# A change to a kernel

A Trainium2 kernel in raw Bass. Each change is traced through the code before it is run; then its result is given, and at the end why.

## The inputs

The reference program's inputs, by name, type and shape:

~~~text
x: float32 [1024, 512]
src: int32 [17408]
dst: int32 [17408]
L0_gnn_W_rel1: float32 [512, 512]
L0_gnn_b_rel1: float32 [512]
L0_gnn_W_root1: float32 [512, 512]
L0_gnn_W_lin1: float32 [512, 512]
L0_gnn_b_lin1: float32 [512]
L0_gnn_W_rel2: float32 [512, 512]
L0_gnn_b_rel2: float32 [512]
L0_gnn_W_root2: float32 [512, 512]
L0_gnn_W_lin2: float32 [512, 512]
L0_gnn_b_lin2: float32 [512]
L0_mix_ln1_s: float32 [2, 512]
L0_mix_ln1_b: float32 [2, 512]
L0_mix_Wq: float32 [2, 512, 512]
L0_mix_bq: float32 [2, 512]
L0_mix_Wk: float32 [2, 512, 512]
L0_mix_bk: float32 [2, 512]
L0_mix_Wv: float32 [2, 512, 512]
L0_mix_bv: float32 [2, 512]
L0_mix_Wo: float32 [2, 512, 512]
L0_mix_bo: float32 [2, 512]
L0_mix_proj: float32 [2, 256, 64]
L0_mix_ln2_s: float32 [2, 512]
L0_mix_ln2_b: float32 [2, 512]
L0_mix_W1: float32 [2, 512, 2048]
L0_mix_b1: float32 [2, 2048]
L0_mix_W2: float32 [2, 2048, 512]
L0_mix_b2: float32 [2, 512]
L0_ffn_router_w: float32 [512, 8]
L0_ffn_w1: float32 [8, 512, 32]
L0_ffn_b1: float32 [8, 32]
L0_ffn_w2: float32 [8, 32, 512]
L0_ffn_b2: float32 [8, 512]
L0_ffn_gamma: float32 [8, 512]
L0_ffn_beta: float32 [8, 512]
~~~

## The kernel

This version passes the check below. Parts that the changes do not touch are left out, as marked.

~~~python
import concourse.bass as bass
from concourse import mybir
from contextlib import ExitStack
N, D, P = 1024, 512, 128
NT, KT = N // P, D // P
H = 2
NH, DH, M = 8, 64, 256
MT = M // P
E_TOT = 2 * 8192 + 1024
EC = E_TOT // P
WIN, NW = 64, N // 64
FIXED, LOOPED = 8, 2
# ... lines 13 to 17 left out
EPS_LN, EPS_MOE, EPS_K = 1e-5, 1e-6, 1e-4
DN = float(DH) ** -0.25
SLOTS, PIECES = 4, 2
MIX_SLOTS = 4 + 2 * FC
# ... lines 22 to 42 left out
FFN_ORDER = [("f", 0), ("f", 1), ("g", 0), ("f", 2), ("g", 1), ("f", 3), ("g", 2), ("g", 3)]
# ... lines 44 to 130 left out
SLOT_OF = {"q": 0, "v": 1, "k": 2, "o": 3} | {name: n % SLOTS for n, name in enumerate(FFN_ORDER)}
# ... lines 132 to 155 left out
def build(nc, x, ends_c, wstream, cols, rows, projt, gcols, b1col, small, w2, ident_c, headmask_c,
          repl_c, iota_c, group_c, window_c, iota8_c, high_c, xt_d, adj_d, out):
    ctx = ExitStack()
    with ctx:
        sem = lambda name: ctx.enter_context(nc.semaphore(name))
        sb = lambda name, shape, dt=f32: ctx.enter_context(nc.sbuf_tensor(name, shape, dt))
# ... lines 162 to 171 left out
        stats = sb("stats", [P, NT, 6])
        mv = sb("mv", [P, 2 * NT, 2])
        vare = sb("vare", [P, 2 * NT])
        rstd_x = sb("rstd_x", [P, NT])
        shift_x = sb("shift_x", [P, NT])
        rstd = sb("rstd", [P, 2 * NT])
        nhalf = sb("nhalf", [P, 2 * NT])
# ... lines 179 to 195 left out
        KB = 1024
        offs, top = {}, (nc.sbuf_base + 31) // 32 * 32
        for name, size in [("slots", 64 * KB), ("stage", 8 * KB), ("xm", 16 * KB), ("ht", 32 * KB), ("q", 16 * KB),
                           ("k", 16 * KB), ("v", 16 * KB + 256), ("nat", 16 * KB), ("work", 8 * KB), ("rows", 6 * KB + 32),
# ... lines 200 to 205 left out
        Whi = at("w_hi", [P, SLOTS, KT, 512], f32r, "slots")
        Wlo = at("w_lo", [P, SLOTS, KT, 512], f32r, "slots", 32 * KB)
        stage = at("stage", [P, 2, 1024], f32, "stage")
        Xm = at("xm", [P, NT, D], f32, "xm")
        hT = at("ht_hi", [P, KT, N], f32r, "ht"), at("ht_lo", [P, KT, N], f32r, "ht", 16 * KB)
# ... lines 211 to 213 left out
        nat = at("nat", [P, NT, D], f32, "nat")
        nat1 = at("nat1", [P, NT, D], f32, "k")
# ... lines 216 to 219 left out
        expk = [at(f"expk{n}", [P, 2, NT, M], f32, region) for n, region in enumerate(("nat", "ht"))]
# ... lines 221 to 228 left out
        xt_lo = at("xt_lo", [P, KT, N], f32r, "nat")
# ... lines 230 to 250 left out
        xfT = [tuple(w[:, 0, :, :] for w in (Whi, Wlo)), tuple(t[:, :, 512:1024] for t in hT)]
        h1 = at("h1", [P, 2, H, 2, 512], f32r, "q")
        small_sb = at("small_sb", [3 * SET, 2, D], f32, "stage")
        w2_sb = at("w2_sb", [P, 2, D], f32, "stage", 4 * KB)
        w2_r = at("w2_hi", [P, 2, D], f32r, "stage"), at("w2_lo", [P, 2, D], f32r, "stage", 4 * KB)
# ... lines 256 to 273 left out
        hotT = at("hot_t", [3 * SET, N], f32r, "nat")
        hot = at("hot", [P, NT, 3 * SET], f32, "hots", 8 * KB)
        logit2 = at("logit2", [P, NT, 2 * EXP], f32, "nat", 7 * KB)
        logit_t = at("logit_t", [2 * EXP, N], f32, "nat", 8 * KB)
        zz = [at(f"z{q}", [P, HALF_NT, D], f32, "slots", 16 * KB + 32 * KB * q) for q in range(2)]
        weighted = [at(f"weighted{n}", [P, 2, D], f32, region, skip * KB)
                    for n, (region, skip) in enumerate((("slots", 8), ("slots", 12), ("nat", 12), ("work", 4)))]
        psA = ctx.enter_context(nc.psum_tensor("ps_a", [P, BANKS, 512], f32))
        psV = ctx.enter_context(nc.psum_tensor("ps_v", [P, BANKS, 512], f32))
        a_full, a_empty = sem("a_full"), sem("a_empty")
# ... lines 284 to 290 stand in the diff
        w_split = sem("w_split")
        staged, split = sem("staged"), sem("split")
        sq_high, sq_split, sq_summed, mask_ready = sem("sq_high"), sem("sq_split"), sem("sq_summed"), sem("mask_ready")
        sq_ready, hi_ready, proj_split = sem("sq_ready"), sem("hi_ready"), sem("proj_split")
        normed = sem("normed")
        var_ready, eps_added, rstd_ready = sem("var_ready"), sem("eps_added"), sem("rstd_ready")
        kmax_ready, kall_ready, kbias_ready = sem("kmax_ready"), sem("kall_ready"), sem("kbias_ready")
        expk_done, vsum_added = sem("expk_done"), sem("vsum_added")
        qbias_ready = sem("qbias_ready")
        rows_used, row_added, x_added, o_high = sem("rows_used"), sem("row_added"), sem("x_added"), sem("o_high")
        v_chain = sem("v_chain")
        p_chain = sem("p_chain")
        hot_ready = sem("hot_ready")
        span_ready, span_all, bounds_ready = sem("span_ready"), sem("span_all"), sem("bounds_ready")
        more_ready = [sem(f"more_ready{w}") for w in range(NW)]
        more_used = [sem(f"more_used{w}") for w in range(NW)]
        most_ready, most_all, most_loaded = sem("most_ready"), sem("most_all"), sem("most_loaded")
        adj_stored, adj_in = [sem("adj_stored0"), sem("adj_stored1")], [sem("adj_in0"), sem("adj_in1")]
        gate_in, gate_exp = sem("gate_in"), sem("gate_exp")
        hots_ready, stored = sem("hots_ready"), sem("stored")
        rows_in, small_in, small_ready = sem("rows_in"), sem("small_in"), sem("small_ready")
        w2_ready, h1_high, h1_split = sem("w2_ready"), sem("h1_high"), sem("h1_split")
        turn_high, squared = sem("turn_high"), sem("squared")
        square_eps, square_root, scale_ready = sem("square_eps"), sem("square_root"), sem("scale_ready")
        pair_summed, summed, last_added, last_summed = (sem(s) for s in ("pair_summed", "summed", "last_added", "last_summed"))
        w_high, high, p_high = sem("w_high"), sem("high"), sem("p_high")
        held = sem("held")
        stats_done, x_normed, nkall_done = sem("stats_done"), sem("x_normed"), sem("nkall_done")
        qmax_done, rden_done, ends_done = sem("qmax_done"), sem("rden_done"), sem("ends_done")
        XT = H * KT
# ... lines 321 to 336 left out
        def nodes(t):
            return slice(t * P, (t + 1) * P)
        def half(h):
            return slice(h * 512, (h + 1) * 512)
# ... lines 341 to 348 left out
            return psV[:, (TV + TAIL_V[name]) % BANKS, :] if name in TAIL_V else psA[:, (TA + TAIL_A[name]) % BANKS, :]
        def scale_empty(name):
            return v_empty if name in TAIL_V else a_empty
        def taken_v(engine, *name):
            engine.wait_ge(v_empty, done(TV + TAIL_V[name]))
        block = ctx.enter_context(nc.Block())
# ... lines 355 to 361 stand in the diff
                sp.dma_start(stage[:, j, :], wstream[0, j]).then_inc(w_in[j], 16)
            sp.dma_start(ends_i[:], ends_c).then_inc(ends_in, 16)
            sp.dma_start(group_no[:], group_c.partition_broadcast(P)).then_inc(ends_in, 16)
            sp.dma_start(headmask[:], headmask_c).then_inc(consts_in, 16)
            sp.dma_start(gcol_sb[:], gcols).then_inc(consts_in, 16)
            sp.dma_start(b1_sb[:], b1col).then_inc(consts_in, 16)
            sp.dma_start(window_no[:], window_c).then_inc(ends_in, 16)
            sp.dma_start(iota8[:], iota8_c).then_inc(consts_in, 16)
            sp.dma_start(high_rows[:], high_c).then_inc(consts_in, 16)
            def load(s):
                for j in range(PIECES):
                    sp.wait_ge(w_split, s * PIECES + (j - 1))
                    sp.dma_start(stage[:, j, :], wstream[s, j]).then_inc(w_in[j], 16)
            load(1)
            load(2)
            sp.wait_ge(a_empty, done(A_JOBS[0][XT_ORDER[-1]]))
            for n in range(2):
                sp.dma_start(xt_d[0, :, 2 * n:2 * n + 2, :], xt_hi[n][:].bitcast(f32)).then_inc(xt_stored, 16)
            sp.dma_start(xt_d[1], xt_lo[:].bitcast(f32)).then_inc(xt_stored, 16)
            with sp.Fori(3, N_SLOTS) as s:
                load(s)
            sp.wait_ge(w_split, N_SLOTS * PIECES)
            sp.dma_start(small_sb[:], small).then_inc(small_in, 16)
            sp.dma_start(w2_sb[:], w2).then_inc(small_in, 16)
            sp.dma_start(repl[:], repl_c).then_inc(small_in, 16)
            for t in range(NT):
                sp.wait_ge(*((summed, t + 1) if t < NT - 1 else (last_summed, 1)))
                sp.dma_start(out[t * P:(t + 1) * P, :], Xm[:, t, :]).then_inc(stored, 16)
            sp.wait_ge(stored, 16 * NT)
        @block.tensor
        def _(pe):
            def mm3(ps, left, right, first, last):
                nc.tensor.matmul(ps, left[0], right[0], start=first, stop=False)
                nc.tensor.matmul(ps, left[0], right[1], start=False, stop=False)
                return nc.tensor.matmul(ps, left[1], right[0], start=False, stop=last)
            def part(tensors, k, columns):
                return tensors[0][:, k, columns], tensors[1][:, k, columns]
            def weight(slot, k, columns=slice(0, 512)):
                return Whi[:, slot, k, columns], Wlo[:, slot, k, columns]
# ... lines 401 to 406 left out
            def turn(ps, sources, full):
                for n, source in enumerate(sources):
                    last = nc.tensor.transpose(ps[:, nodes(n)], source, ident[:])
                last.then_inc(full, 1)
            def into_t(w, right, m, h, ps):
# ... lines 412 to 419 stand in the diff
                return lambda k, columns=slice(0, 512): weight(n, k, columns)
            pe.wait_ge(ident_in, 16)
            def mix_layer(L):
                MIX_A, a0, v0, s0 = A_JOBS[L], A_OFF[L], L * NV, L * NS
                def bank(ring, name):
                    return bank_a(MIX_A[name], a0) if ring == "a" else bank_v(MIX_V[name], v0)
# ... lines 426 to 429 left out
                def weight_slot(name):
                    pe.wait_ge(w_split, L * (MIX_SLOTS * PIECES) + (MIX_W[L][name] + 1) * PIECES)
                    return slot_of(SLOT_OF[name])
                def need_split(name):
                    pe.wait_ge(split, s0 + done(MIX_SPLIT[name]))
                def turn_normed(name):
                    which, h, k = name
                    source = nat1 if which == "n1" else nat
                    pe.wait_ge(normed, L * NORM_MIX + (NT * (which == "n2") + 4 * (h + 1)))
                    turn(bank("a", name), [source[:, 4 * h + n, nodes(k)] for n in range(4)], a_full)
                def turn_next_layer():
                    a1 = A_OFF[L + 1]
                    pe.wait_ge(normed, (L + 1) * NORM_MIX + 4)
                    for name in N1_ORDER[:KT]:
                        turn(bank_a(A_JOBS[L + 1][name], a1), [nat1[:, n, nodes(name[2])] for n in range(4)], a_full)
                def turn_residual(h):
                    pe.wait_ge(x_normed, 4 * (h + 1))
                    for k in range(KT):
                        turn(bank("a", ("xt", h, k)), [Xm[:, 4 * h + i, nodes(k)] for i in range(4)], a_full)
                def sum_squares(n):
                    _, m, h = QK_ORDER[n]
                    quarter = n // KT
                    if m == 0:
                        bank("v", ("norm", quarter))
# ... lines 454 to 458 left out
                    last.then_inc(*((v_full, 1) if m == KT - 1 else (sq_summed, 1)))
                def turn_norms(quarter):
                    ps = bank("v", ("turned", quarter))
# ... lines 462 to 466 left out
                    last.then_inc(v_full, 1)
                def scores(source, pair, s, banks, full):
                    for n in range(2):
                        for part_, i in ((0, 0), (0, 1), (1, 0)):
                            for j in range(2):
                                head = slice(DH * j, DH * (j + 1))
# ... lines 473 to 477 left out
                def score_queries(g):
                    pair, s = divmod(g, NT // 2)
                    if s == 0:
                        written_a(("q", pair, H - 1))
                    scores(qS, pair, s, [bank("a", ("ddq", g, j)) for j in range(2)], a_full)
                def ddk(pair, tiles=range(NT // 2)):
                    for s in tiles:
                        scores(kS, pair, s, [bank("v", ("ddk", pair, s, j)) for j in range(2)], v_full)
                def count_window(block):
# ... lines 487 to 490 left out
                    ps = bank("a", ("win", n))
# ... lines 492 to 497 left out
                        for i in range(LOOPED):
                            last = nc.tensor.matmul(ps, more_low[:, i, :], more_key[:, i, :], start=False, stop=False)
                        last.then_inc(more_used[w], LOOPED)
                    nc.tensor.matmul(ps, hot_low[:, FIXED - 1, :], hot_key[:, FIXED - 1, :], start=False,
                                     stop=True).then_inc(a_full, 1)
# ... lines 503 to 510 stand in the diff
                        for name in N1_ORDER[KT:]:
                            turn_normed(name)
                    if L == 0 and t in (4, 6):
                        turn_residual(t // 2 - 2)
                if L == 0:
                    pe.wait_ge(mask_ready, 1)
                for i, name in enumerate(QK_ORDER):
                    which, m, h = name
                    slot = weight_slot(which)
                    into_t(slot, hT, m, h, bank("a", name)).then_inc(a_full, 1)
# ... lines 521 to 532 left out
                for what, g in attention_order():
# ... lines 534 to 541 left out
                    elif what == "tr":
                        for j in range(2):
                            written_a(("ddq", g, j))
                            turn(bank("a", ("tr", g, j)), [work[:, j, M * n + m * P:M * n + (m + 1) * P]
                                                           for m in range(MT) for n in range(2)], a_full)
                    else:
                        for j in range(2):
                            ps = bank("v", (what, g, j))
                            if what == "ctx":
# ... lines 551 to 560 left out
                                last.then_inc(v_full, 1)
                            else:
# ... lines 563 to 571 left out
                                last.then_inc(v_full, 1)
                written_v(("at", STEPS - 1, 1))
                for h in range(H):
                    for k in range(KT):
                        turn(bank("a", ("o", h, k)), [V[:, 4 * h + n, k, 1:1 + P] for n in range(4)], a_full)
                slot = weight_slot("o")
                for t in range(NT):
                    written_a(("o", t // 4, KT - 1))
                    into_nat(slot, hT, t, bank("v", ("wo", t))).then_inc(v_full, 1)
# ... lines 581 to 583 left out
                for kind, c in FFN_ORDER:
                    slot = weight_slot((kind, c))
                    if kind == "f":
                        for name in by_halves(("f", c)) if c else F0_ORDER[KT:]:
                            if name[0] == "n2":
                                turn_normed(name)
                                continue
                            _, _, m, h = name
                            need_split(("n2", h, KT - 1))
                            into_t(slot, hT, m, h, bank("a", name)).then_inc(a_full, 1)
                            count_window(name)
                    else:
                        need_split(("f", c, KT - 1, H - 1))
                        for t in range(NT):
                            into_nat(slot, fT[c % 2], t, bank("v", ("g", c, t))).then_inc(v_full, 1)
# ... lines 599 to 604 left out
            pe.wait_ge(w_split, (W_GNN + 1) * PIECES)
            for t in range(NT):
                into_nat(slot_of(0), hT, t, bank_v(GV + t)).then_inc(v_full, 1)
            def turn_experts_input(h):
                pe.wait_ge(normed, NORM_M + HALF_NT * (h + 1))
# ... lines 610 to 613 left out
            def lin(t):
# ... lines 615 to 620 left out
                last.then_inc(v_full, 1)
# ... lines 622 to 636 left out
            def turn_logits(h):
# ... lines 638 to 642 left out
                last.then_inc(v_full, 1)
# ... lines 644 to 660 left out
            def second_layer(q, t):
# ... lines 662 to 667 left out
                last.then_inc(v_full, 1)
# ... lines 669 to 674 left out
            for L in range(LAYERS):
# ... lines 676 to 705 left out
                pe.wait_ge(w_split, w0 + (W_GNN + 2) * PIECES)
                for m in range(KT):
                    conv(0, m)
                if L < LAYERS - 1:
                    for m in range(KT):
                        conv(1, m)
                    pe.wait_ge(w_split, w0 + (W_GNN + 3) * PIECES)
                    for h in range(H):
                        pe.wait_ge(split, L * 16 + done(SP_G + KT * (h + 1) - 1))
                        for m in range(KT):
                            into_t(slot_of(2), hT, m, h, bank_a(GA + 8 + h * KT + m, L * 16)).then_inc(a_full, 1)
                    pe.wait_ge(w_split, (W_GNN + GNN_SLOTS + 1) * PIECES)
                    for t in range(NT):
                        if t % 4 == 0:
                            pe.wait_ge(split, L * 16 + done(SP_G + 11 + t))
                        into_nat(slot_of(0), hT, t, bank_v(GV + NT + t, L * NT)).then_inc(v_full, 1)
            conv(1, 0)
            pe.wait_ge(w_split, N_SLOTS * PIECES)
# ... lines 724 to 769 left out
                second_layer(0, t)
                if t == NT - 1:
                    pick_scales(NT - 2)
                second_layer(1, t)
            pick_scales(NT - 1)
        @block.scalar
# ... lines 776 to 782 stand in the diff
                act.wait_ge(split, base_s + free(n))
                if own_wait:
                    hold(act)
                nc.scalar.activation(work[:, n % 4, :], psA[:, i % BANKS, :], func, **how).then_inc(a_empty, 1)
            def load_proj(L):
                act.dma_start(proj_sb[:], projt[L]).then_inc(par_in, 16)
            def load_rows(L):
                act.dma_start(rows_sb[:], rows[L].partition_broadcast(P)).then_inc(rows_in, 16)
            def high_weight(s, slot):
                for j in range(PIECES):
# ... lines 793 to 799 stand in the diff
                MIX_A, a0, s0, v0 = A_JOBS[L], A_OFF[L], L * NS, L * NV
                act.wait_ge(col_in, L * 16 + 16)
                def out(name, func, **how):
                    evacuate(MIX_A[name], MIX_SPLIT[name], a0, s0, func, **how)
                def column(n):
                    return col_sb[:, n:n + 1]
                for name in N1_ORDER if L == 0 else N1_ORDER[KT:]:
# ... lines 807 to 812 stand in the diff
                            nc.scalar.activation(Xm[:, t, :], nat[:, t, :], ACT.Identity, scale=rstd_x[:, t:t + 1],
                                                 bias=shift_x[:, t:t + 1]).then_inc(x_normed, 1)
                if L == 0:
                    for name in XT_ORDER:
                        _, h, k = name
                        act.wait_ge(a_full, a0 + (MIX_A[name] + 1))
# ... lines 819 to 827 left out
                for n, name in enumerate(QK_ORDER):
# ... lines 829 to 832 left out
                    if n >= 2:
                        if (n - 1) % KT:
                            act.wait_ge(sq_summed, L * 12 + (n - 1 - (n - 1) // KT))
                        else:
                            act.wait_ge(v_full, v0 + (MIX_V[("norm", (n - 2) // KT)] + 1))
# ... lines 838 to 843 left out
                def take_turned(g):
                    for j in range(2):
                        i = MIX_A[("tr", g, j)]
                        act.wait_ge(a_full, a0 + (i + 1))
                        if g:
                            act.wait_ge(v_full, v0 + (MIX_V[("at", g - 1, j)] + 1))
# ... lines 850 to 871 left out
                for h in range(H):
                    for k in range(KT):
                        i = MIX_A[("o", h, k)]
                        act.wait_ge(a_full, a0 + (i + 1))
                        nc.scalar.activation(hT[0][:, k, half(h)], psA[:, i % BANKS, :], ACT.Copy).then_inc(o_high, 1)
# ... lines 877 to 887 left out
                def high_part(block):
# ... lines 889 to 892 left out
                    act.wait_ge(*((a_full, a0 + (MIX_A[user] + 1)) if ring == "a" else (v_full, v0 + (MIX_V[user] + 1))))
                    act.wait_ge(w_in[j], s * 16 + 16)
                    hold(act)
                    nc.scalar.activation(Whi[:, slot_number(n), 2 * j:2 * j + 2, :].rearrange("p a b -> p (a b)"),
                                         stage[:, j, :], ACT.Copy).then_inc(w_high, 1)
# ... lines 898 to 909 left out
                for name in ffn_sequence():
                    if name[0] == "g":
                        if name == ("g", FC - 1, 0) and L < LAYERS - 1:
                            act.wait_ge(a_empty, A_OFF[L] + done(MIX_A[("f", FC - 1, KT - 1, H - 1)]))
# ... lines 914 to 920 left out
                    else:
                        out(name, ACT.Gelu_apprx_tanh, bias=column(24 + 4 * name[1] + name[2]))
                        high_part(name)
                        if L == LAYERS - 1 and name == ("f", FC - 1, KT - 1, H - 1):
                            act.wait_ge(xt_stored, 48)
                            for i in range(2):
                                act.dma_start(hT[i][:].bitcast(f32), xt_d[i]).then_inc(xt_in, 16)
# ... lines 928 to 933 left out
            act.wait_ge(v_full, V_BASE - NT)
# ... lines 935 to 938 left out
            act.wait_ge(v_full, V_BASE)
            for t in range(NT):
                act.dma_start(x_again[t // 4][:, t % 4, :], x[t * P:(t + 1) * P, :]).then_inc(again_in, 16)
            for n in range(H * KT):
                evacuate(GA + n, SP_G + n, 0, 0, ACT.Identity, True, bias=gbias(0, n % KT))
            for n in range(H * KT):
# ... lines 945 to 957 left out
            def raise_gates(h):
                act.wait_ge(gate_in, h + 1)
                tiles = slice(HALF_NT * h, HALF_NT * (h + 1))
# ... lines 961 to 972 left out
            def square(t):
                for q in range(2):
                    taken_v(act, "z", q, t)
                    n = 2 * t + q
                    column = slice(n, n + 1)
# ... lines 978 to 1004 left out
        def _(pool):
            nc.gpsimd.memset(nhalf[:], -0.5).then_inc(p_chain, 1)
# ... lines 1007 to 1011 left out
            def low_weight(s, slot):
                for j in range(PIECES):
                    whole = slice(2 * j, 2 * j + 2)
                    hi, lo = (w[:, slot, whole, :].rearrange("p a b -> p (a b)") for w in (Whi, Wlo))
                    pool.wait_ge(w_high, s * PIECES + (j + 1))
                    nc.gpsimd.tensor_tensor(lo, stage[:, j, :], hi.bitcast(f32), ALU.subtract).then_inc(w_split, 1)
            def split_weight(s, slot, pieces=range(PIECES)):
                for j in pieces:
                    whole = slice(2 * j, 2 * j + 2)
                    hi, lo = (w[:, slot, whole, :].rearrange("p a b -> p (a b)") for w in (Whi, Wlo))
                    pool.wait_ge(w_in[j], s * 16 + 16)
                    hold(pool)
                    nc.gpsimd.tensor_copy(hi, stage[:, j, :]).then_inc(w_high, 1)
                    pool.wait_ge(w_high, s * PIECES + (j + 1))
                    nc.gpsimd.tensor_tensor(lo, stage[:, j, :], hi.bitcast(f32), ALU.subtract).then_inc(w_split, 1)
            def inverse_deviation(base, n, columns, eps=EPS_LN):
                pool.wait_ge(var_ready, base + (n + 1))
                hold(pool)
                nc.gpsimd.tensor_scalar(vare[:, columns], mv[:, columns, 1], eps, None, ALU.add).then_inc(eps_added, 1)
                pool.wait_ge(eps_added, base + (n + 1))
                nc.gpsimd.tensor_tensor(rstd[:, columns], vare[:, columns], nhalf[:, columns], ALU.pow).then_inc(rstd_ready, 1)
            def both_halves(base, n, eps=EPS_LN):
# ... lines 1034 to 1047 stand in the diff
            nc.gpsimd.tensor_tensor(rstd_x[:], rstd_x[:], nhalf[:, 0:NT], ALU.pow).then_inc(p_chain, 1)
            pool.wait_ge(p_chain, 3)
            nc.gpsimd.tensor_tensor(shift_x[:], mv[:, 0:NT, 0], rstd_x[:], ALU.mult).then_inc(p_chain, 1)
            pool.wait_ge(p_chain, 4)
            nc.gpsimd.tensor_scalar(shift_x[:], shift_x[:], -1.0, None, ALU.mult).then_inc(rstd_x_ready, 1)
            pool.wait_ge(split, done(MIX_SPLIT[N1_ORDER[KT - 1]]))
            low_weight(1, SLOT_OF["k"])
            pool.wait_ge(split, done(MIX_SPLIT[N1_ORDER[-1]]))
            split_weight(2, SLOT_OF["q"])
            pool.wait_ge(xt_stored, 48)
            def mix_layer(L):
                MIX_A, a0, v0 = A_JOBS[L], A_OFF[L], L * NV
                w_base = L * MIX_SLOTS
                def load(n, last_user):
# ... lines 1062 to 1064 left out
                    else:
                        pool.wait_ge(v_full, v0 + (MIX_V[name] + 1))
                    split_weight(w_base + n, slot_number(n))
                for t in range(1, NT):
# ... lines 1069 to 1071 left out
                    nc.gpsimd.tensor_tensor(vsum[:], V[:, 0, :, :] if t == 1 else vsum[:], V[:, t, :, :],
                                            ALU.add).then_inc(vsum_added, 1)
# ... lines 1074 to 1093 left out
            for t in range(NT):
                nc.gpsimd.tensor_tensor(Xm[:, t, :], Xm[:, t, :], x_again[t // 4][:, t % 4, :], ALU.add).then_inc(x_added, 1)
            pool.wait_ge(v_full, GV + NT)
# ... lines 1097 to 1104 left out
            def scale(t, first, last):
                columns = slice(2 * t + first, 2 * t + last)
                pool.wait_ge(squared, 2 * t + last)
                nc.gpsimd.tensor_scalar(square_mean[:, columns], square_mean[:, columns], EPS_MOE, None,
                                        ALU.add).then_inc(square_eps, last - first)
                pool.wait_ge(square_eps, 2 * t + last)
                nc.gpsimd.tensor_tensor(gscale[:, columns], square_mean[:, columns], nhalf[:, columns],
                                        ALU.pow).then_inc(square_root, last - first)
                pool.wait_ge(square_root, 2 * t + last)
                nc.gpsimd.tensor_tensor(gscale[:, columns], gscale[:, columns], gate[:, 2 + first:2 + last, t],
                                        ALU.mult).then_inc(scale_ready, last - first)
            def add_pair(t):
                (taken_v if ("gamma", 1, t) in TAIL_V else taken_a)(pool, "gamma", 1, t)
                both = weighted[t % 4]
                nc.gpsimd.tensor_tensor(both[:, 0, :], both[:, 0, :], both[:, 1, :], ALU.add).then_inc(pair_summed, 1)
            def add_experts(t):
                pool.wait_ge(pair_summed, t + 1)
                nc.gpsimd.tensor_tensor(Xm[:, t, :], Xm[:, t, :], weighted[t % 4][:, 0, :], ALU.add).then_inc(summed, 1)
# ... lines 1123 to 1135 left out
        def _(dve):
            dve.sem_inc(v_empty, BANKS)
            dve.sem_inc(split, BANKS)
            def statistics(source, columns, last_of=4):
                for t in columns:
                    last = nc.vector.bn_stats(stats[:, t % NT, :], source(t))
                    if (t + 1) % last_of == 0:
                        last.then_inc(stats_done, 1)
            def aggregate(columns, count):
                dve.wait_ge(stats_done, count)
                hold(dve)
                for t in columns:
                    last = nc.vector.bn_aggr(mv[:, t, :], stats[:, t % NT, :])
                last.then_inc(var_ready, 1)
            def half_tiles(h):
                return range(4 * h, 4 * h + 4)
            def normalise_half(source, dest, sem_, h, base=0, n=0):
                dve.wait_ge(rstd_ready, base + (n + h + 1))
                for t in half_tiles(h):
                    nc.vector.tensor_scalar(dest[:, t, :], source(t), mv[:, t, 0:1], rstd[:, t:t + 1],
                                            ALU.subtract, ALU.mult).then_inc(sem_, 1)
            def split_block(n, base, hi, lo, after=None):
                dve.wait_ge(a_empty, after)
                nc.vector.tensor_copy(hi, work[:, n % 4, :]).then_inc(high, 1)
                dve.wait_ge(high, base + (n + 1))
                nc.vector.tensor_tensor(lo, work[:, n % 4, :], hi.bitcast(f32), ALU.subtract).then_inc(split, 1)
            steps = [0]
            def then(instruction):
                steps[0] += 1
                instruction.then_inc(v_chain, 1)
# ... lines 1166 to 1184 stand in the diff
                    i = MIX_V[name]
                    dve.wait_ge(v_full, v0 + (i + 1))
                    return psV[:, i % BANKS, :]
                def split_t(name, tensors, k, h):
                    split_block(MIX_SPLIT[name], s0, tensors[0][:, k, half(h)], tensors[1][:, k, half(h)],
                                after=a0 + done(MIX_A[name]))
                def split_residual(h):
                    for k in range(KT):
                        dve.wait_ge(xt_high, h * KT + k + 1)
                        nc.vector.tensor_tensor(xt_lo[:, k, half(h)], psA[:, MIX_A[("xt", h, k)] % BANKS, :],
                                                xt_hi[k // 2][:, k % 2, half(h)].bitcast(f32), ALU.subtract).then_inc(a_empty, 1)
# ... lines 1196 to 1201 stand in the diff
                nc.vector.tensor_copy(proj_r[0][:], proj_sb[:]).then_inc(proj_split, 1)
                dve.wait_ge(proj_split, L * 2 + 1)
                nc.vector.tensor_tensor(proj_r[1][:], proj_sb[:], proj_r[0][:].bitcast(f32),
                                        ALU.subtract).then_inc(proj_split, 1)
                dve.wait_ge(rows_in, L * 16 + 16)
                nc.vector.memset(V[:, :, :, 0:2 * DH + 2:2 * DH + 1], 1.0)
                for t in range(NT):
                    ps = job("v", t)
                    nc.vector.tensor_tensor(V[:, t, :, 1:1 + P], ps.rearrange("p (h d) -> p h d", d=P),
                                            rows_sb[:, 0, :].rearrange("p (h d) -> p h d", d=P), ALU.add).then_inc(v_empty, 1)
                    if t == 2:
                        for k in range(KT):
                            split_t(("n1", 1, k), hT, k, 1)
# ... lines 1215 to 1219 left out
                def split_squares(n):
# ... lines 1221 to 1223 left out
                    nc.vector.tensor_tensor(sq_lo[:, n % 2, :], sq[:, n % 2, :], sq_hi[:, n % 2, :].bitcast(f32),
                                            ALU.subtract).then_inc(sq_split, 1)
                def take_norms(quarter):
                    ps = job("norm", quarter)
                    nc.vector.tensor_scalar(norm_rows[:], ps[0:NH, :], -0.5 * DN * DN, None, ALU.mult).then_inc(v_empty, 1)
                def take_turned(quarter):
                    is_q, h = divmod(quarter, H)
# ... lines 1231 to 1233 left out
                def low_parts(n):
# ... lines 1235 to 1238 left out
                    nc.vector.scalar_tensor_tensor(out=dest[1][:, m, half(h)], in0=psA[:, i % BANKS, :],
                                                   scalar=col_sb[:, column:column + 1],
                                                   in1=dest[0][:, m, half(h)].bitcast(f32), op0=ALU.add,
                                                   op1=ALU.subtract).then_inc(a_empty, 1)
                def ddk(pair, tiles=range(NT // 2)):
                    for s in tiles:
                        for j in range(2):
                            ps = job("ddk", pair, s, j)
                            nc.vector.tensor_scalar(expk[pair % 2][:, j, 2 * s:2 * s + 2, :],
                                                    ps.rearrange("p (t m) -> p t m", m=M), 1.0, -3.0e38, ALU.mult, ALU.max,
# ... lines 1249 to 1254 left out
                def k_bias(pair):
                    dve.wait_ge(kall_ready, L * (NH // 2) + (pair + 1))
                    nc.vector.tensor_scalar(nkall[:, pair, :], kall[:, pair, :], -DN, None, ALU.mult).then_inc(nkall_done, 1)
                    dve.wait_ge(nkall_done, L * (NH // 2) + (pair + 1))
                    for j in range(2):
                        last = nc.vector.tensor_scalar(kbias[:, pair, j, :], ndiag[:, 1, :, 2 * pair + j],
                                                       nkall[:, pair, j:j + 1], None, ALU.add)
# ... lines 1262 to 1279 left out
                def blocks():
# ... lines 1281 to 1283 left out
                    nc.vector.tensor_scalar(block_p[:, 1, :], block_p[:, 0, :], -1.0, None, ALU.mult).then_inc(span_ready, 1)
                def keys():
# ... lines 1286 to 1288 left out
                    then(nc.vector.scalar_tensor_tensor(out=key[:, 0:EC], in0=block_p[:, 0, :], scalar=float(7 * WIN),
                                                        in1=key[:, 0:EC], op0=ALU.mult, op1=ALU.add))
                    then(nc.vector.tensor_scalar(part_i[:], ends_i[:, 0, :], 7, None, ALU.arith_shift_right))
                    then(nc.vector.tensor_copy(part_f[:], part_i[:]))
                    then(nc.vector.scalar_tensor_tensor(out=key[:, 0:EC], in0=part_f[:], scalar=float(WIN), in1=key[:, 0:EC],
                                                        op0=ALU.mult, op1=ALU.add))
# ... lines 1295 to 1311 left out
                for what, g in attention_order():
# ... lines 1313 to 1322 left out
                    for j in range(2):
# ... lines 1324 to 1327 left out
                        elif what == "ddq":
# ... lines 1329 to 1333 left out
                            nc.vector.scalar_tensor_tensor(out=qbias[:, g % 4, j, :], in0=qmax[:, g % 2, j, :], scalar=-DN,
                                                           in1=ndiag[:, 0, 2 * s:2 * s + 2, 2 * pair + j], op0=ALU.mult,
                                                           op1=ALU.add).then_inc(qbias_ready, 1)
                        else:
# ... lines 1338 to 1340 left out
                            nc.vector.tensor_tensor(V[:, 2 * s:2 * s + 2, pair, 1 + DH * j:1 + DH * (j + 1)], ps[:, :, 1 - j:1 - j + DH],
                                                    rden[:, g % 2, j, :].unsqueeze(2).to_broadcast([P, 2, DH]),
                                                    ALU.mult).then_inc(v_empty, 1)
# ... lines 1344 to 1347 left out
                for h in range(H):
                    for k in range(KT):
                        dve.wait_ge(o_high, L * H * KT + h * KT + k + 1)
                        nc.vector.tensor_tensor(hT[1][:, k, half(h)], psA[:, MIX_A[("o", h, k)] % BANKS, :],
                                                hT[0][:, k, half(h)].bitcast(f32), ALU.subtract).then_inc(a_empty, 1)
                def onto_residual(name, t):
                    ps = job(*name)
                    nc.vector.tensor_tensor(Xm[:, t, :], ps, Xm[:, t, :], ALU.add).then_inc(v_empty, 1)
# ... lines 1356 to 1395 left out
                def low_part(block):
# ... lines 1397 to 1399 left out
                    s, whole = L * MIX_SLOTS + n, slice(2 * j, 2 * j + 2)
                    hi, lo = (w[:, slot_number(n), whole, :].rearrange("p a b -> p (a b)") for w in (Whi, Wlo))
                    dve.wait_ge(w_high, s * PIECES + (j + 1))
                    nc.vector.tensor_tensor(lo, stage[:, j, :], hi.bitcast(f32), ALU.subtract).then_inc(w_split, 1)
# ... lines 1404 to 1448 left out
            def take_p(t, i, base, p_base):
                dve.wait_ge(v_full, base + (i + 1))
# ... lines 1451 to 1453 left out
                nc.vector.tensor_tensor(Pr[1][:, t, :], psV[:, i % BANKS, :], Pr[0][:, t, :].bitcast(f32),
                                        ALU.subtract).then_inc(v_empty, 1)
# ... lines 1456 to 1470 left out
            def tail_job(*name):
                i = TV + TAIL_V[name]
                dve.wait_ge(v_full, i + 1)
# ... lines 1474 to 1477 left out
            def low_turned(h):
                for k in range(KT):
                    dve.wait_ge(turn_high, h * KT + k + 1)
                    nc.vector.tensor_tensor(xfT[h][1][:, k, :], psA[:, (TA + TAIL_A["turn", h, k]) % BANKS, :],
                                            xfT[h][0][:, k, :].bitcast(f32), ALU.subtract).then_inc(a_empty, 1)
            def onto_graph(t):
                ps = tail_job("lin", t)
                nc.vector.scalar_tensor_tensor(out=Xm[:, t, :], in0=ps, scalar=0.0, in1=Xm[:, t, :], op0=ALU.max,
                                               op1=ALU.add).then_inc(v_empty, 1)
# ... lines 1487 to 1490 left out
            def normalise_experts(h):
                dve.wait_ge(rstd_ready, LN_M + h + 1)
                for n in range(HALF_NT):
                    t = HALF_NT * h + n
                    nc.vector.tensor_scalar(Xf[h][:, n, :], residual(t), mv[:, t, 0:1], rstd[:, t:t + 1],
                                            ALU.subtract, ALU.mult).then_inc(normed, 1)
            def prepare_experts():
                dve.wait_ge(w_split, (W_GNN + 5) * PIECES)
# ... lines 1499 to 1519 left out
                nc.vector.scalar_tensor_tensor(out=small_r[:], in0=small_r[:].bitcast(f32), scalar=high_rows[:, 0:1],
                                               in1=small_sb[:], op0=ALU.mult, op1=ALU.add).then_inc(small_ready, 1)
                dve.wait_ge(small_ready, 1)
                then(nc.vector.tensor_copy(w2_r[0][:], w2_sb[:]))
                nc.vector.tensor_tensor(w2_r[1][:], w2_sb[:], w2_r[0][:].bitcast(f32), ALU.subtract).then_inc(w2_ready, 1)
                nc.vector.memset(hot[:], 0.0)
            def choose(h):
# ... lines 1527 to 1534 left out
                nc.vector.tensor_tensor(gate[:, 0, tiles], best[:, tiles, 1], best[:, tiles, 0], ALU.subtract).then_inc(gate_in, 1)
# ... lines 1536 to 1555 left out
                nc.vector.tensor_tensor(hot[:, tiles, 2 * SET + 2 * EXP:2 * SET + 3 * EXP], gated[:, 0, tiles, :],
                                        gated_hi[:, tiles, :].bitcast(f32), ALU.subtract).then_inc(hots_ready, 1)
            def low_hidden(h):
                for m in range(2):
                    dve.wait_ge(h1_high, 2 * h + m + 1)
                    nc.vector.tensor_tensor(h1[:, m, h, 1, :], h1[:, m, h, 1, :].bitcast(f32), h1[:, m, h, 0, :].bitcast(f32),
                                            ALU.subtract).then_inc(h1_split, 1)
            def mask_hidden(h, q):
# ... lines 1564 to 1566 left out
                for m in range(2):
                    i = TA + TAIL_A["mask", q, m, h]
                    dve.wait_ge(a_full, i + 1)
                    nc.vector.tensor_tensor(hm[q][h][:, m, :, :],
                                            psA[:, i % BANKS, :].unsqueeze(1).to_broadcast([P, 2, 512]),
                                            h1[:, m, h, :, :].bitcast(f32), ALU.mult).then_inc(a_empty, 1)
            def add_z(q, t):
                h, n = divmod(t, HALF_NT)
                nc.vector.tensor_tensor(zz[q][:, n, :], tail_job("z", q, t), Xf[h][:, n, :], ALU.add).then_inc(v_empty, 1)
            def scale_job(name):
                dve.wait_ge(*((v_full, TV + TAIL_V[name] + 1) if name in TAIL_V else (a_full, TA + TAIL_A[name] + 1)))
                return scale_bank(name)
            def weigh(q, t):
# ... lines 1580 to 1582 left out
                nc.vector.scalar_tensor_tensor(out=weighted[t % 4][:, q, :], in0=zz[q][:, t % HALF_NT, :],
                                               scalar=gscale[:, column], in1=ps, op0=ALU.mult,
                                               op1=ALU.mult).then_inc(scale_empty(name), 1)
            def add_shift(t):
                name = "beta", t
                nc.vector.tensor_tensor(Xm[:, t, :], scale_job(name), Xm[:, t, :], ALU.add).then_inc(scale_empty(name), 1)
# ... lines 1589 to 1644 left out
            for q in range(2):
# ... lines 1646 to 1649 left out
                nc.vector.tensor_tensor(Xm[:, last, :], weighted[last % 4][:, q, :], Xm[:, last, :],
                                        ALU.add).then_inc(last_summed if q else last_added, 1)
def kernel(**inputs):
# ... lines 1653 to 1659 left out
    def slot(w):
        return w.reshape(PIECES, 2, P, 512).transpose(0, 2, 1, 3).reshape(PIECES, P, 1024)
    def columns(v):
# ... lines 1663 to 1717 left out
~~~

## The check

Each version is built for the chip and then run in the instruction-level simulator with its race detector on. The run must end, and the outputs must be finite and agree with the reference within bounds. A version can fail by a data race, a semaphore race, a deadlock, NaN or inf, wrong values, a read of memory that it has not written, or a refusal by the build. The simulator fills memory that was never written with NaN and refuses most reads of bytes that still belong to an earlier tile. The race detector takes semaphore waits and drains, with what follows from them, as order. Queue order serves between TensorE's matmuls and transposes, except in the row-tile case below; on another engine it does not order a compute instruction's write after an earlier compute instruction's read, whatever the distance. It also counts as data races, when nothing orders them, two engines on one PSUM bank and 32-partition quadrant, reads included; two matmuls from different row tiles of one tiling mode into one bank and quadrant; and two Pool instructions in which different Q7 cores both read or both write the same 16 partitions, the cores being counted from each operand's start partition. A wait on an engine's compute instruction covers its earlier compute instructions. Most reads of SBUF or PSUM bytes last written under another tensor's name are refused, padding included.

## Change 1, to the kernel above

~~~diff
--- before.py
+++ after.py
@@ -284,7 +284,8 @@
         v_full, v_empty = sem("v_full"), sem("v_empty")
         consts_in, col_in, par_in, ends_in, iota_in, ident_in, again_in = (sem(s) for s in
             ("consts_in", "col_in", "par_in", "ends_in", "iota_in", "ident_in", "again_in"))
-        x_in = [sem("x_in0"), sem("x_in1")]
+        x_in = [sem("x_in0"), sem("x_in1"), sem("x_in2"), sem("x_in3")]
+        first_stats, first_var, first_eps, first_rstd = (sem(s) for s in ("first_stats", "first_var", "first_eps", "first_rstd"))
         rstd_x_ready = sem("rstd_x_ready")
         xt_stored, xt_in, xt_high = sem("xt_stored"), sem("xt_in"), sem("xt_high")
         w_in = [sem("w_in0"), sem("w_in1")]
@@ -355,7 +356,7 @@
         @block.sync
         def _(sp):
             for t in range(1, NT, 2):
-                sp.dma_start(nat[:, t, :], x[t * P:(t + 1) * P, :]).then_inc(x_in[t // 4], 16)
+                sp.dma_start(nat[:, t, :], x[t * P:(t + 1) * P, :]).then_inc(x_in[t // 2], 16)
                 if t == 3:
                     sp.dma_start(ident[:], ident_c).then_inc(ident_in, 16)
             for j in range(PIECES):
@@ -412,8 +413,10 @@
                 for k in range(KT):
                     last = mm3(ps, w(k, nodes(m)), part(right, k, half(h)), k == 0, k == KT - 1)
                 return last
-            def into_nat(w, left, t, ps):
+            def into_nat(w, left, t, ps, ready=None):
                 for k in range(KT):
+                    if ready:
+                        ready(k)
                     last = mm3(ps, part(left, k, nodes(t)), w(k), k == 0, k == KT - 1)
                 return last
             def slot_of(n):
@@ -503,8 +506,14 @@
                 if L == 0:
                     for name in N1_ORDER[:KT]:
                         turn_normed(name)
-                slot = weight_slot("v")
+                def first_block(k):
+                    pe.wait_ge(w_split, k // 2 + 1)
+                    need_split(("n1", 0, k))
+                slot = slot_of(SLOT_OF["v"]) if L == 0 else weight_slot("v")
                 for t in range(NT):
+                    if L == 0 and t == 0:
+                        into_nat(slot, hT, t, bank("v", ("v", t)), first_block).then_inc(v_full, 1)
+                        continue
                     need_split(("n1", t // 4, KT - 1))
                     into_nat(slot, hT, t, bank("v", ("v", t))).then_inc(v_full, 1)
                     if t == 2:
@@ -776,7 +785,7 @@
         def _(act):
             act.sem_inc(a_empty, BANKS)
             for t in range(0, NT, 2):
-                act.dma_start(nat[:, t, :], x[t * P:(t + 1) * P, :]).then_inc(x_in[t // 4], 16)
+                act.dma_start(nat[:, t, :], x[t * P:(t + 1) * P, :]).then_inc(x_in[t // 2], 16)
             act.dma_start(col_sb[:], cols[0]).then_inc(col_in, 16)
             def evacuate(i, n, base_a, base_s, func, own_wait=False, **how):
                 act.wait_ge(a_full, base_a + (i + 1))
@@ -793,7 +802,6 @@
                     act.wait_ge(w_in[j], s * 16 + 16)
                     nc.scalar.activation(Whi[:, slot, 2 * j:2 * j + 2, :].rearrange("p a b -> p (a b)"), stage[:, j, :],
                                          ACT.Copy).then_inc(w_high, 1)
-            high_weight(0, SLOT_OF["v"])
             load_proj(0)
             load_rows(0)
             def mix_layer(L):
@@ -807,6 +815,7 @@
                     k = name[2]
                     out(name, ACT.Identity, scale=column(k), bias=column(4 + k))
                     if L == 0 and name == N1_ORDER[KT - 1]:
+                        act.wait_ge(w_split, PIECES)
                         high_weight(1, SLOT_OF["k"])
                         act.wait_ge(rstd_x_ready, 1)
                         for t in range(NT):
@@ -1034,14 +1043,28 @@
                 for h in range(H):
                     inverse_deviation(base, n + h, slice(4 * h, 4 * h + 4), eps)
             def first_deviation(h):
-                columns = slice(4 * h, 4 * h + 4)
+                columns = slice(4, NT) if h else slice(2, 4)
                 pool.wait_ge(var_ready, h + 1)
                 hold(pool)
                 nc.gpsimd.tensor_scalar(vare[:, columns], mv[:, columns, 1], 1.0 + EPS_LN, EPS_LN * EPS_LN, ALU.mult,
                                         ALU.add).then_inc(eps_added, 1)
                 pool.wait_ge(eps_added, h + 1)
                 nc.gpsimd.tensor_tensor(rstd[:, columns], vare[:, columns], nhalf[:, columns], ALU.pow).then_inc(rstd_ready, 1)
+            def pair_deviation():
+                columns = slice(0, 2)
+                pool.wait_ge(first_var, 1)
+                nc.gpsimd.tensor_scalar(vare[:, columns], mv[:, columns, 1], 1.0 + EPS_LN, EPS_LN * EPS_LN, ALU.mult,
+                                        ALU.add).then_inc(first_eps, 1)
+                pool.wait_ge(first_eps, 1)
+                nc.gpsimd.tensor_tensor(rstd[:, columns], vare[:, columns], nhalf[:, columns], ALU.pow).then_inc(first_rstd, 1)
+            def high_pieces():
+                for j in range(PIECES):
+                    pool.wait_ge(w_in[j], 16)
+                    nc.gpsimd.tensor_copy(Whi[:, SLOT_OF["v"], 2 * j:2 * j + 2, :].rearrange("p a b -> p (a b)"),
+                                          stage[:, j, :]).then_inc(w_high, 1)
+            pair_deviation()
             first_deviation(0)
+            high_pieces()
             first_deviation(1)
             nc.gpsimd.tensor_scalar(rstd_x[:], mv[:, 0:NT, 1], EPS_LN, None, ALU.add).then_inc(p_chain, 1)
             pool.wait_ge(p_chain, 2)
@@ -1166,19 +1189,31 @@
                 dve.wait_ge(v_chain, steps[0])
             residual = lambda t: Xm[:, t, :]
             loaded = lambda t: nat[:, t, :]
-            def low_weight(s, slot):
-                for j in range(PIECES):
-                    whole = slice(2 * j, 2 * j + 2)
-                    hi, lo = (w[:, slot, whole, :].rearrange("p a b -> p (a b)") for w in (Whi, Wlo))
-                    dve.wait_ge(w_high, s * PIECES + (j + 1))
-                    nc.vector.tensor_tensor(lo, stage[:, j, :], hi.bitcast(f32), ALU.subtract).then_inc(w_split, 1)
-            for h in range(H):
-                dve.wait_ge(x_in[h], 64)
-                statistics(loaded, half_tiles(h))
-                aggregate(half_tiles(h), h + 1)
-                if h == 0:
-                    normalise_half(loaded, nat1, normed, 0)
-            low_weight(0, SLOT_OF["v"])
+            def low_piece(j):
+                hi, lo = (w[:, SLOT_OF["v"], 2 * j:2 * j + 2, :].rearrange("p a b -> p (a b)") for w in (Whi, Wlo))
+                dve.wait_ge(w_high, j + 1)
+                nc.vector.tensor_tensor(lo, stage[:, j, :], hi.bitcast(f32), ALU.subtract).then_inc(w_split, 1)
+            def normalise_pair(p):
+                for t in range(2 * p, 2 * p + 2):
+                    nc.vector.tensor_scalar(nat1[:, t, :], loaded(t), mv[:, t, 0:1], rstd[:, t:t + 1],
+                                            ALU.subtract, ALU.mult).then_inc(normed, 1)
+            dve.wait_ge(x_in[0], 32)
+            for t in range(2):
+                last = nc.vector.bn_stats(stats[:, t, :], loaded(t))
+            last.then_inc(first_stats, 1)
+            dve.wait_ge(first_stats, 1)
+            for t in range(2):
+                last = nc.vector.bn_aggr(mv[:, t, :], stats[:, t, :])
+            last.then_inc(first_var, 1)
+            dve.wait_ge(x_in[1], 32)
+            statistics(loaded, range(2, 4))
+            aggregate(range(2, 4), 1)
+            dve.wait_ge(first_rstd, 1)
+            normalise_pair(0)
+            dve.wait_ge(rstd_ready, 1)
+            normalise_pair(1)
+            dve.wait_ge(x_in[2], 32)
+            statistics(loaded, range(4, 6))
             def mix_layer(L):
                 MIX_A, a0, v0, s0 = A_JOBS[L], A_OFF[L], L * NV, L * NS
                 def job(*name):
@@ -1196,6 +1231,11 @@
                 if L == 0:
                     for k in range(KT):
                         split_t(("n1", 0, k), hT, k, 0)
+                        if k < PIECES:
+                            low_piece(k)
+                    dve.wait_ge(x_in[3], 32)
+                    statistics(loaded, range(6, NT))
+                    aggregate(half_tiles(1), 2)
                 normalise_half(loaded if L == 0 else residual, nat1, normed, 1, L * 4, LN_FIRST)
                 dve.wait_ge(col_in, L * 16 + 16)
                 dve.wait_ge(par_in, L * 16 + 16)
~~~

### Trace

1. Hunks in order.
   - `x_in` grows from two semaphores to four, and `first_stats`, `first_var`, `first_eps` and `first_rstd` are new.
   - SP's odd tile loads, and later ACT's even ones, increment `x_in[t // 2]`.
   - `into_nat` takes an optional `ready(k)`.
   - For L = 0, t = 0 the PE waits per k through `first_block`.
   - ACT loses `high_weight(0, ...)` and gains a wait `w_split >= PIECES` before `high_weight(1, ...)`.
   - Pool gains `pair_deviation` (columns 0:2 of `vare`, `rstd`) and `high_pieces` (Whi slot "v"), and `first_deviation(0)` shrinks to columns 2:4.
   - DVE's opening runs by pairs, `low_piece(k)` goes between the first `split_t` calls, and the statistics of tiles 6 and 7 and the second `aggregate` move into `mix_layer(0)`.

2. Loads of x. Tiles 0..7 give indices 0,0,1,1,2,2,3,3, one tile of each pair from ACT and one from SP. Each semaphore ends at 32, and DVE waits for 32 on all four. The Trainium skill says an intermediate DMA count does not tell which bytes landed; 32 needs both loads in full. ACT also reads all of `nat` when it makes Xm: the chain is `x_in[3]`, the DVE statistics, `var_ready` 2, Pool, `rstd_x_ready`, ACT. Tiles 0..5 were waited for earlier on the same DVE, so they are covered.

3. Statistics counts. Can `stats_done` or `var_ready` lag? `statistics(loaded, range(2, 4))` increments at t = 3, since (3+1)%4 = 0, giving 1. `range(4, 6)` increments nothing. `range(6, NT)` increments at t = 7, giving 2. `aggregate(range(2, 4), 1)` and `aggregate(half_tiles(1), 2)` wait for exactly 1 and 2, and the second wait covers the bn_stats of tiles 4 and 5, which are earlier on DVE. Tiles 0 and 1 use `first_stats`, waited for before their bn_aggr. `var_ready` still totals 2, so later bases hold.

4. Data on the pair path. DVE writes mv 0,1 and raises `first_var`; Pool waits, writes `vare[:, 0:2]`, waits on its own `first_eps`, computes the pow, and raises `first_rstd`; DVE waits for that before `normalise_pair(0)`. The reads of both `rstd` and DVE's own `mv` are thus ordered.
   Does the pow read `nhalf` before its memset lands? The Trainium skill requires a wait between dependent Pool operations whose cores differ. Here the `first_eps` wait is on a Pool instruction later than the memset, and such a wait covers earlier ones. Closed by `pool.wait_ge(first_eps, 1)`.
   Columns 2:4 go by `var_ready` 1 and `rstd_ready` 1, then `normalise_pair(1)`. Columns 4:8 go by 2. All eight `rstd` columns are written, with the same formula.

5. `pair_deviation` has no `hold(pool)`. The body of `hold` is left out, but `split_block` and `low_weight` also act straight after a wait, so the wait itself supplies the order printed here. Operands are SBUF and the ops match `first_deviation`.

6. `normed`: two increments from each pair make 4, which is what `turn_normed` needs for h = 0 (`4 * (h + 1)`). The second half still brings it to 8 through `normalise_half(..., 1, ...)`. That call waits for `rstd_ready` at `LN_FIRST + 2`; the value of `LN_FIRST` is left out, but the `rstd_ready` total from the opening is unchanged at 2.

7. Weight 0. Pool `high_pieces` waits `w_in[j] >= 16`, copies to Whi and raises `w_high` to 1, 2. DVE `low_piece(j)` waits for j+1, writes Wlo and raises `w_split` to 1, 2. SP's `load(1)` overwrites `stage[:, 0]` at `w_split >= 1` and `stage[:, 1]` at 2. Could it overwrite Pool's source early? Pool's read precedes `w_high`, which precedes `low_piece`, which precedes `w_split`; both readers are finished. An SBUF f32 to f32r copy on Pool is the operation that `split_weight` performs.

8. Do increments of two engines mix on `w_high`? Pool makes 1 and 2, ACT makes 3 and 4. Without order, DVE's wait for 1 might be met by ACT. ACT's new `act.wait_ge(w_split, PIECES)` stands before `high_weight(1, ...)`, and `w_split` 2 needs `w_high` 2. On `w_split`, DVE makes 1 and 2, and Pool's 3 needs `w_high` 3, which comes after ACT saw `w_split` 2. The sequence is single-valued.

9. PE `first_block(k)`: k = 0, 1 wait for `w_split` 1; k = 2, 3 wait for 2. Piece j holds k = 2j and 2j+1 (`2 * j:2 * j + 2`), so both Whi and Wlo are ready: Wlo by DVE, Whi by the transitive `w_high`. `need_split(("n1", 0, k))` covers both parts of hT at that k, columns 0:128. The bank is obtained by `bank("v", ...)` before the first matmul, as before. `slot_of(...)` returns the callable that `w(k)` uses. For t = 1 all pieces have been waited for.

10. Deadlock trace. PE turns four blocks after `normed` 4. ACT evacuates those four into the four `work` slots before it waits for `w_split` 2. DVE runs `split_t` 0, `low_piece(0)`, `split_t` 1, `low_piece(1)`, `split_t` 2 and 3; these need only ACT's four evacuations and Pool's `high_pieces`. Pool reaches `high_pieces` after `var_ready` 1, which DVE raises before any of this, and SP's stage loads are unconditional. ACT is then released. Pool's `first_deviation(1)` waits for `var_ready` 2, which DVE raises after `split_t` 3. DVE then waits for `rstd_ready`, which Pool gives without ACT. PE's second half turns at t == 2 with `normed` 8; DVE needs no V bank freed before that. No cycle appears.

11. Reuse of bytes. `xt_lo` lies over `nat`, and DVE reads of `nat` now happen later. Its writes wait for `xt_high`, which ACT reaches after all N1 evacuations, hence after every `normed` increment was consumed by PE. `normalise_pair`, the moved bn_stats and `normalise_half(1)` are all covered. Later writes to `vare`, `rstd`, `mv` and `stats` follow `first_rstd`, `var_ready` and `rstd_ready` handshakes.

12. Weighing. Every added wait has its increment, and each new producer is ordered before its reader. The riskiest access is the handover of `w_high` from Pool to ACT with the stage reuse; `act.wait_ge(w_split, PIECES)` and SP's `w_split` wait close it. Left-out users of `x_in` or `hold` remain a small doubt. The forecast is that the version will pass.

Verdict before the run: it passes the check (chance of passing: 89 in 100).

### Result

The version passed the check. It also gave the right result on a Trainium2 chip.

## Why change 1 passed

A near version failed with a semaphore race:

~~~text
SemaphoreRace: Activation (I-7667) increments semaphore 213:w_high from 2 to 3 and is not ordered after DVE (I-9609)'s wait for it >= 2, which can be met by Pool (I-9252) (incremented it to 2) and also by this update: on hardware the wait may pass after either.
~~~

From that version to this one:

~~~diff
--- before.py
+++ after.py
@@ -816,4 +816,5 @@
                     out(name, ACT.Identity, scale=column(k), bias=column(4 + k))
                     if L == 0 and name == N1_ORDER[KT - 1]:
+                        act.wait_ge(w_split, PIECES)
                         high_weight(1, SLOT_OF["k"])
                         act.wait_ge(rstd_x_ready, 1)
~~~

The easiest place to break was `w_high`, now raised by Pool for piece 0 and piece 1 of the "v" weight and then by ACT for the "k" weight. DVE's `low_piece(1)` waits for `w_high` 2, which must mean both Pool copies in `high_pieces` are done.

ACT's first increment has only a partial brake without the added line. `high_weight(1, ...)` waits for `w_in[0]` at 32; SP issues that load at `w_split` 1, which `low_piece(0)` raises after Pool's first copy. So ACT could increment while Pool's second copy was still open.

The near version lacks `act.wait_ge(w_split, PIECES)`, and its message names this case: ACT's increment from 2 to 3 is not ordered after DVE's wait for at least 2, which Pool met. That DVE wait is likely the one in `low_piece(1)`.

With the line, ACT starts only at `w_split` 2. `low_piece(1)` raises that after its `w_high` wait has passed. The check lists a semaphore race as a failure, and the message states the rule behind it: different increments must not be able to meet one wait. The version passed and was right on a chip; no chip run of the near version is shown.

The trace in hindsight. The forecast was right. Step 8 decided it: Pool makes 1 and 2, ACT 3 and 4, and ACT's new wait stands between them; the near version's message confirms that this order is needed. Step 10 rightly found that ACT's wait needs only its four earlier evacuations, Pool's copies and DVE's pieces, so no cycle arises.

One sentence of step 8 names the wrong wait. It says that without order DVE's wait for 1 might be met by ACT, but ACT's first increment already follows that wait through `w_split` 1, SP's load and `w_in[0]`; the exposed wait is the one for 2, as the message says. Step 5 rested on the left-out body of `hold`, and step 6 on the left-out value of `LN_FIRST`. The passing result settles both doubts for this version: `pair_deviation` without `hold(pool)` is accepted, and the later `rstd_ready` counts hold.

To carry over. When part of a counted semaphore's increments moves to another engine, check for every wait on the earlier counts, not merely for the first of them, that the next engine's first increment is ordered after that wait or after the increments that it counted.
